# A change to a kernel

A Trainium2 kernel in raw Bass. Each change is traced through the code before it is run; then its result is given, and at the end why.

## The inputs

The reference program's inputs, by name, type and shape:

~~~text
L0_attn_x: float32 [16, 512, 128]
L0_attn_norm1_w: float32 [128]
L0_attn_in_proj_w: float32 [548, 128]
L0_attn_conv_w: float32 [288, 4]
L0_attn_conv_b: float32 [288]
L0_attn_A_log: float32 [4, 16]
L0_attn_dt_bias: float32 [4]
L0_attn_D: float32 [4]
L0_attn_out_proj_w: float32 [128, 256]
L0_attn_norm2_w: float32 [128]
L0_attn_gate_w: float32 [352, 128]
L0_attn_up_w: float32 [352, 128]
L0_attn_down_w: float32 [128, 352]
L0_ffn_weight_q: int8 [128, 128]
L0_ffn_weight_scale: float32 [128]
L0_ffn_bias: float32 [128]
~~~

## The kernel

This version passes the check below. Parts that the changes do not touch are left out, as marked.

~~~python
from contextlib import ExitStack
import numpy as np
import concourse.bass as bass
from concourse import mybir
ALU = mybir.AluOpType
ACT = mybir.ActivationFunctionType
AX = mybir.AxisListType
F32 = mybir.dt.float32
BF16 = mybir.dt.bfloat16
I8 = mybir.dt.int8
I32 = mybir.dt.int32
P = 128
NB, SEQ = 16, 512
BP = 2
PAIRS = NB // BP
T = BP * SEQ
NT = T // P
CB = SEQ // P
NH, DH, NS = 4, 64, 16
DI = NH * DH
NF = 352
FT = [128, 128, 96]
SUB = 32
NSUB = P // SUB
TAPS = 4
BCW = T // 4
# ... lines 27 to 30 left out
SEM_DMA = 16
C_CW, C_CB, C_BCW, C_BCB, C_D, C_DTB, C_ALOG, C_N1, C_N2 = 0, 8, 10, 14, 15, 17, 18, 19, 20
N_COLS = 21
R_ID, R_ONES, R_MASK, R_ALOG, R_WS, R_BIAS, R_SEL = 0, 1, 2, 3, 4, 5, 6
N_ROWS = 7
HL = P // BP
MID, OWN, NR = 4, 20, 24
def reused(engine, sem, n):
    if not (isinstance(n, int) and n == 0):
        engine.wait_ge(sem, n)
def build(nc, x, w_in, w_rep, w_gu, w_out, w_down, w_q, cols, rows, out):
    x_t = x.rearrange("b (c p) d -> (b c) p d", p=P)
    out_t = out.rearrange("b (c p) d -> (b c) p d", p=P)
    with ExitStack() as ctx:
# ... lines 45 to 52 left out
        wgu = sb("wgu", [P, 2, NF])
        wo = sb("wo", [P, 2, P])
        wd = sb("wd", [P, 3, P])
        wq8 = sb("wq8", [P, P // 4], I32)
        wq = sb("wq", [P, P], BF16)
        col = sb("col", [P, N_COLS])
        row = sb("row", [P, N_ROWS, P])
# ... lines 60 to 69 left out
        xa = sb("xa", [P, NT, P])
        xf = sb("xf", [P, NT, P])
# ... lines 72 to 82 left out
        xqT = sb("xqT", [P, 2, T], BF16)
# ... lines 84 to 115 left out
        hnT = sb("hnT", [P, T])
        sg = sb("sg", [P, T])
        ff = sb("ff", [P, 3, T])
        g = sb("g", [P, NT, P])
        res = sb("res", [P, NT, P])
        W0 = ps("W0", [P, T])
        W1 = ps("W1", [P, T])
        W2 = ps("W2", [P, T])
        X = ps("X", [P, SEQ])
        Xc = X[:, 0:DH * (CB - 1)].rearrange("p (d j) -> p d j", j=CB - 1)
        Y = ps("Y", [P, SEQ])
# ... lines 127 to 146 left out
        (keT_mm, keT_ready, g_mm, gs_ready, within_mm, ku_mm, state, o_mm, skip_added, yg_ready, out_mm, h_ready,
         h_sq, h_rstd, hn_ready, hnT_mm, hnT_ready, gu_mm, gsilu, ff_ready, down_mm,
         gq_mm, g_scaled, g_wscaled, g_bias, g_ready, s_ready, sg_done, part_ready, res_ready) = sems(
# ... lines 150 to 152 left out
        ident = row[:, R_ID, :]
        first_loads = [(col[:], cols), (row[:, 0:R_SEL], rows[:, 0:R_SEL]), (win[:], w_in), (wrep[:], w_rep), (wq8[:], w_q)]
        later_loads = [(row[:, R_SEL:], rows[:, R_SEL:]), (wgu[:], w_gu), (wo[:], w_out), (wd[:], w_down)]
        FIRST = SEM_DMA * len(first_loads)
        LATER = SEM_DMA * len(later_loads)
        POOL_SET_FIRST = 9
        def c(k, n=1):
# ... lines 160 to 165 stand in the diff
                stage(k, k % 2)
        def has_cur(k):
            return not isinstance(k, int) or k >= 0
        def has_next(k):
            return not isinstance(k, int) or k + 1 < PAIRS
        def has_norm(k):
            return not isinstance(k, int) or k + 2 < PAIRS
        def has_load(k):
            return not isinstance(k, int) or k + 3 < PAIRS
        def chunks(a):
            return a.rearrange("p (c t) -> p c t", t=P) if len(a.shape) == 2 else a.rearrange("p b (c t) -> p (b c) t", t=P)
        @block.sync
        def _(sp_):
            def tokens(t, q, first=0, n=NT):
                return t[bass.ds(q * NT + first, n)].rearrange("c p d -> p c d")
# ... lines 181 to 193 left out
            def stage(k, par):
                n = k + 1
                if has_cur(k):
                    reused(sp_, res_ready, 2 * k)
                    sp_.dma_start(xf[:], tokens(x_t, k)).then_inc(xf_in, SEM_DMA)
                if has_next(k):
                    sp_.wait_ge(rx_ready, n + 1)
                    lanes(rt, rx, lambda a, phase: a, rt_in)
                    sp_.wait_ge(k_parts, n + 1)
                    lanes(kc, kk, lambda a, phase: a[:, 1 - phase].rearrange("p (c t) -> p c t", t=P), kc_in)
                    sp_.wait_ge(q_parts, n + 1)
                    lanes(qf, qq, lambda a, phase: a[:, phase].rearrange("p (c t) -> p c t", t=P), qf_in)
                if has_load(k):
# ... lines 207 to 216 stand in the diff
            nc.gpsimd.memset(mhalf[:], -0.5).then_inc(pool_set, 1)
            nc.gpsimd.memset(eps[:, 0, :], 1e-5).then_inc(pool_set, 1)
            nc.gpsimd.memset(eps[:, 1, :], 1e-6).then_inc(pool_set, 1)
            nc.gpsimd.memset(hx[:, :, P:], float(np.sqrt(P * 1e-6))).then_inc(pool_set, 1)
# ... lines 221 to 225 left out
            def norm_factors(m):
                pool.wait_ge(mean_var, NT * (m + 1))
                TT(st[:, 0, :], mv[:, :, 1], eps[:, 0, :], ALU.add).then_inc(rstd_t, 1)
                pool.wait_ge(rstd_t, m + 1)
                TT(st[:, 1, :], st[:, 0, :], mhalf[:], ALU.pow).then_inc(rstd, 1)
                pool.wait_ge(rstd, m + 1)
                TT(st[:, 2, :], st[:, 1, :], st[:, 1, :], ALU.mult).then_inc(r1_t, 1)
                pool.wait_ge(r1_t, 3 * m + 1)
                TT(st[:, 3, :], st[:, 2, :], mv[:, :, 1], ALU.mult).then_inc(r1_t, 1)
                pool.wait_ge(r1_t, 3 * m + 2)
                TT(st[:, 3, :], st[:, 3, :], eps[:, 1, :], ALU.add).then_inc(r1_t, 1)
                pool.wait_ge(r1_t, 3 * m + 3)
                TT(st[:, 4, :], st[:, 3, :], mhalf[:], ALU.pow).then_inc(r1, 1)
            def factors_of_h(k, b):
# ... lines 240 to 245 stand in the diff
                n = k + 1
                if not has_cur(k):
                    norm_factors(k + 2)
                if has_next(k):
                    pool.wait_ge(big_ready, n + 1)
                    reused(pool, q_c, n)
# ... lines 252 to 254 left out
                    TT(ekq[:, 0].rearrange(sub, t=SUB), big[:, :, 0:P].rearrange(sub, t=SUB), own, ALU.subtract).then_inc(own_diff, 1)
                    TT(ekq[:, 1].rearrange(sub, t=SUB), own, big[:, :, 1:].rearrange(sub, t=SUB), ALU.subtract).then_inc(own_diff, 1)
# ... lines 257 to 259 left out
                    TT(mid_to_end, mids.unsqueeze(3).broadcast_to([P, CB, NSUB, NSUB]),
                       ends.unsqueeze(2).broadcast_to([P, CB, NSUB, NSUB]), ALU.subtract).then_inc(block_diff, 1)
                    TT(rx[:, :, 0:MID], big[:, :, 0:1].broadcast_to([P, CB, NSUB]), ends, ALU.subtract).then_inc(block_diff, 1)
                    pool.wait_ge(block_diff, 4 * n + 2)
                    TT(rx[:, :, OWN:], starts, mids, ALU.subtract).then_inc(block_diff, 1)
# ... lines 265 to 270 stand in the diff
                if has_next(k):
                    blocks = "p c (k t) -> p c k t"
                    pool.wait_ge(rt_in, LANES_IN * (n + 1))
                    pool.wait_ge(kc_in, LANES_IN * (n + 1))
                    reused(pool, keT_mm, 2 * n)
                    to_end = rt[:, :, MID + NSUB - 1:OWN:NSUB].unsqueeze(3).broadcast_to([P, NT, NSUB, SUB])
                    TT(ke[:].rearrange(blocks, t=SUB), kc[:].rearrange(blocks, t=SUB), to_end, ALU.mult).then_inc(ke_ready, 1)
# ... lines 278 to 280 left out
                    TT(q0b, qf[:].rearrange(blocks, t=SUB), rt[:, :, OWN:].unsqueeze(3).broadcast_to([P, NT, NSUB, SUB]), ALU.mult).then_inc(qa_ready, 1)
                    pool.wait_ge(qa_ready, n + 1)
                    reused(pool, g_mm, 2 * NH * n)
                    for i in range(NSUB - 1):
                        later = rt[:, :, MID + NSUB * i + i:MID + NSUB * i + NSUB - 1]
                        TT(qc[:, :, i, SUB * (i + 1):].rearrange(blocks, t=SUB), q0b[:, :, i + 1:, :],
                           later.unsqueeze(3).broadcast_to([P, NT, NSUB - 1 - i, SUB]), ALU.mult).then_inc(qc_ready, 1)
                    pool.wait_ge(qc_ready, 3 * (n + 1))
# ... lines 289 to 308 stand in the diff
                        TT(res[:, cc], g[:, cc], xf[:, cc], ALU.add).then_inc(res_ready, 1)
            stages(stage)
        @block.tensor
        def _(pe):
            mm, transpose = nc.tensor.matmul, nc.tensor.transpose
            def project_sequence(W, w, par, b):
                return mm(W[:, SEQ * b:SEQ * b + SEQ], w, xrT[:, par, b, TAPS - 1:], start=True, stop=True)
            def project(W, w, par, sem):
                for b in range(BP):
                    i_ = project_sequence(W, w, par, b)
                i_.then_inc(sem, 1)
            def spread_bc(W, sel, which):
                for j in range(4):
                    b, half = divmod(j, 2)
                    i_ = mm(W[HL * b:HL * b + HL, SEQ * half + BCW * which:SEQ * half + BCW * which + BCW],
                            sel[32 * j:32 * j + 32, :], bcn[32 * j:32 * j + 32, :], start=True, stop=True)
                i_.then_inc(rep_mm, 1)
            def front_tokens(m, W):
                pe.wait_ge(xr_ready, m + 1)
                for b in range(BP):
                    for j in range(CB * b, CB * b + CB):
                        i_ = transpose(W[:, P * j:P * j + P], xr[:, j, :], ident)
                    i_.then_inc(xrT_mm, 1)
            def front_bc(m, par):
                for j in range(4):
# ... lines 334 to 336 left out
                    i_ = mm(Y[32 * j:32 * j + 32, 0:BCW + TAPS - 1], win[:, 2 * DI:2 * DI + 2 * NS],
                            xrT[:, par, b, t0:t0 + BCW + TAPS - 1], start=True, stop=True)
                i_.then_inc(bc_mm, 1)
            def front_dt(m, par):
                for b in range(BP):
                    i_ = mm(X[HL * b:HL * b + HL, :], wrep[:], xrT[:, par, b, TAPS - 1:], start=True, stop=True)
                i_.then_inc(dt_mm, 1)
            def u_to_tokens(half, n, par, W):
                for j in range(CB):
                    for c_ in range(2):
                        t0 = (half * CB + j) * P
                        i_ = transpose(W[:, DI * j + P * c_:DI * j + P * c_ + P], u[:, par, c_, t0:t0 + P], ident)
                i_.then_inc(uT_mm, 1)
            def keys_to_tokens(k, b):
                for j in range(CB - 1):
                    i_ = transpose(Y[:, P * j:P * j + P], ke[:, CB * b + j, :], ident)
                i_.then_inc(keT_mm, 1)
            def scores(k, b, c_):
                W = (W1, W2)[c_]
                last = [None, None]
                for j in range(CB):
                    for i in range(NSUB):
                        s0 = SUB * i
                        for e in range(2):
                            r = slice(32 * (2 * c_ + e), 32 * (2 * c_ + e) + 32)
                            last[e] = mm(W[s0:s0 + SUB, SEQ * e + P * j + s0:SEQ * e + P * j + P],
                                         kc[r, CB * b + j, s0:s0 + SUB], qc[r, CB * b + j, i, s0:], start=True, stop=True)
                last[0].then_inc(g_mm, 1)
                last[1].then_inc(g_mm, 1)
            def state_terms(k, b):
                pe.wait_ge(keT_ready, 2 * k + b + 1)
                pe.wait_ge(uT_ready, 2 * k + 2)
                reused(pe, state, 2 * k + b)
                for j in range(CB - 1):
                    for hh in range(NH):
                        i_ = mm(Xc[32 * hh:32 * hh + 32, :, j],
                                keT[:, j, 32 * hh:32 * hh + 32], uT[:, CB * b + j, DH * hh:DH * hh + DH],
                                start=True, stop=True)
                i_.then_inc(ku_mm, 1)
            def outputs_within(k, b, c_):
                if b:
                    pe.wait_ge(skip_added, 4 * k + c_ + 1)
                pe.wait_ge(gs_ready, NH * (2 * k + b) + 2 * c_ + 2)
                for j in range(CB):
                    for e in range(2):
                        hh = 2 * c_ + e
                        i_ = mm(W0[DH * e:DH * e + DH, SEQ * c_ + P * j:SEQ * c_ + P * j + P],
                                uT[:, CB * b + j, DH * hh:DH * hh + DH], gs[:, hh, P * j:P * j + P], start=(j == 0),
                                stop=(j == 0), skip_group_check=True)
                i_.then_inc(within_mm, 1)
            def outputs_from_state(k, b):
                pe.wait_ge(q0_ready, k + 1)
                pe.wait_ge(state, 2 * k + b + 1)
                for j in range(1, CB):
                    for e in range(2):
                        for c_ in range(2):
                            r = slice(32 * (2 * c_ + e), 32 * (2 * c_ + e) + 32)
                            i_ = mm(W0[DH * e:DH * e + DH, SEQ * c_ + P * j:SEQ * c_ + P * j + P], sbd[r, :, j - 1],
                                    q0[r, CB * b + j, :], start=False, stop=True, skip_group_check=True)
                i_.then_inc(o_mm, 2)
            def output_projection(k, par, b):
                W = (Y, W0)[b]
                for j in range(CB):
                    for c_ in range(2):
# ... lines 401 to 411 stand in the diff
                w = FT[f]
                return mm(W[0:w, SEQ * b:SEQ * b + SEQ], wgu[:, which, P * f:P * f + w], hnT[:, SEQ * b:SEQ * b + SEQ],
                          start=True, stop=True)
            def gate_up(k, W, which, f):
                for b in range(BP):
                    if which == 0 and f == 0:
                        pe.wait_ge(hnT_ready, 2 * k + b + 1)
                    i_ = gate_up_sequence(k, W, which, f, b)
                i_.then_inc(gu_mm, 1)
            def normalised_to_features(k, W, b):
                pe.wait_ge(hn_ready, 2 * k + b + 1)
                for j in range(CB):
                    i_ = transpose(W[:, P * j:P * j + P], hn[:, CB * b + j, :], ident)
                i_.then_inc(hnT_mm, 1)
            def down(k, b):
                for j in range(CB * b, CB * b + CB):
                    for f in range(3):
                        w = FT[f]
# ... lines 430 to 458 stand in the diff
            pe.wait_ge(ones_set, 1)
            keep_busy(W0[:, 0:SEQ], 9)
            pe.wait_ge(scaled_first, 2)
            pe.wait_ge(act_set, 6)
            pe.wait_ge(pool_set, POOL_SET_FIRST)
            def z_last(n, par, b, W):
                mm(W, win[:, P:DI], xrT[:, par, b, TAPS - 1:], start=True, stop=True).then_inc(z_mm, 1)
# ... lines 466 to 469 left out
            def sum_squares(n):
                pe.wait_ge(bc_sq, n + 1)
                mm(Y[:, 0:BCW], row[:, R_ONES, :], bcs[:], start=True, stop=True).then_inc(ss_mm, 1)
            def quantised_to_features(n):
                pe.wait_ge(xq_ready, n + 1)
                pe.wait_ge(ss_ln, 4 * n + 1)
                for j in range(NT):
                    i_ = transpose(Yb[:, P * j:P * j + P], xq[:, j, :], identb[:])
                i_.then_inc(xqT_mm, 1)
# ... lines 479 to 482 left out
            def first_stage():
# ... lines 484 to 508 left out
                keys_to_tokens(0, 0)
                pe.wait_ge(uT_ready, 1)
                parts_in_place(0)
                scores(0, 0, 0)
            def stage(k, par):
                n, nxt = k + 1, 1 - par
                has_n = has_next(k)
# ... lines 516 to 530 stand in the diff
                reused(pe, s_ready, 2 * k)
                outputs_within(k, 0, 0)
# ... lines 533 to 545 stand in the diff
                outputs_within(k, 1, 1)
                pe.wait_ge(keT_ready, 2 * k + 2)
# ... lines 548 to 562 stand in the diff
                pe.wait_ge(yg_ready, 4 * k + 4)
                output_projection(k, par, 1)
                pe.wait_ge(q_c, n + 1)
                project(W2, win[:, 0:P], nxt, z_mm)
                pe.wait_ge(h_ready, 2 * k + 2)
                normalised_to_features(k, W0[:, 0:SEQ], 0)
                pe.wait_ge(state, 2 * k + 2)
# ... lines 570 to 577 left out
                pe.wait_ge(gsilu, 3 * k + 1)
# ... lines 579 to 581 left out
                pe.wait_ge(ff_ready, 3 * k + 1)
                gate_up(k, W2, 1, 1)
                pe.wait_ge(gsilu, 3 * k + 2)
                gate_up(k, W0, 0, 2)
                quantised_branch(k, par, 1)
                pe.wait_ge(ff_ready, 3 * k + 2)
                gate_up(k, W2, 1, 2)
# ... lines 589 to 594 stand in the diff
                pe.wait_ge(u_ready, 2 * n + 2)
# ... lines 596 to 601 stand in the diff
                    front_dt(k + 2, par)
                parts_in_place(n)
                pe.wait_ge(uT_ready, 2 * n + 2)
                pe.wait_ge(gsilu, 3 * k + 3)
                down(k, 0)
                scores(n, 0, 0)
                down(k, 1)
            stages(stage)
        @block.scalar
        def _(act):
            A = nc.scalar.activation
# ... lines 613 to 620 left out
            def evacuate_keys(k, b):
                act.wait_ge(keT_mm, 2 * k + b + 1)
                reused(act, ku_mm, 2 * k + b)
                A(keT[:], chunks(Y[:, 0:P * (CB - 1)]), ACT.Copy).then_inc(keT_ready, 1)
            def evacuate_u(n, half, W):
                act.wait_ge(uT_mm, 2 * n + half + 1)
                A(uT[:, CB * half:CB * half + CB, :], W[:].rearrange("p (c d) -> p c d", d=DI), ACT.Copy).then_inc(uT_ready, 1)
            def squares(k, b):
                act.wait_ge(h_ready, 2 * k + b + 1)
                for j in range(CB * b, CB * b + CB):
                    A(hnx[:, j, :], hx[:, j, :], ACT.Square, accum_out=hst[:, 0, j:j + 1]).then_inc(h_sq, 1)
            def evacuate_hnT(k, W, b):
                act.wait_ge(hnT_mm, 2 * k + b + 1)
                A(hnT[:, SEQ * b:SEQ * b + SEQ], W, ACT.Copy).then_inc(hnT_ready, 1)
# ... lines 635 to 643 stand in the diff
                A(ekq[:], ekq[:], ACT.Exp, scale=0.5).then_inc(own_exp, 1)
            def block_decays(n):
                act.wait_ge(block_diff, 4 * (n + 1))
                A(rx[:], rx[:], ACT.Exp, scale=0.5).then_inc(rx_ready, 1)
            def chunk_decays(n):
                act.wait_ge(rt_in, LANES_IN * (n + 1))
                reused(act, state, 2 * n)
                over = rt[:, :, NSUB - 1].rearrange("p (b j) -> p b j", j=CB)[:, :, 1:CB - 1]
                A(rho[:, :, :, 1:], over.unsqueeze(2).broadcast_to([P, BP, DH, CB - 2]), ACT.Copy).then_inc(rho_ready, 1)
# ... lines 653 to 701 left out
            def half_angles(n):
                act.preload_act_table_set("trig_and_small")
                act.wait_ge(atan_in, n + 1)
                A(sr[:], sr[:], ACT.Arctan).then_inc(atan, 1)
# ... lines 706 to 729 left out
            def first_stage():
# ... lines 731 to 754 left out
                for b in range(BP):
                    silu_z_last(0, b, W0[:, SEQ * b:SEQ * b + SEQ])
                evacuate_u(0, 0, W1)
# ... lines 758 to 768 stand in the diff
                    norms_of_bc(n)
                    evacuate_quantised(n, nxt)
                evacuate_keys(k, 1)
                if has_n:
                    own_decays(n)
                    block_decays(n)
                    half_angles(n)
# ... lines 776 to 801 stand in the diff
                evacuate_hnT(k, W0[:, 0:SEQ], 0)
                silu_z(n, W2)
                evacuate_hnT(k, W0[:, SEQ:T], 1)
                gate(0)
                silu_z_last(n, 0, X[:])
                silu_z_last(n, 1, Y[:])
# ... lines 808 to 814 left out
                scale_quantised(k, par, 1)
                place_own_queries(n)
                evacuate_keys(n, 0)
                silu_u(n, nxt, 1)
                if has_norm(k):
                    front_tokens(k + 2, par, W0)
                evacuate_u(n, 0, W1)
# ... lines 822 to 832 stand in the diff
            V = nc.vector
            def token_stats(m):
                dve.wait_ge(xa_in, SEM_DMA * (m + 1))
                reused(dve, mean_var, NT * m)
                for j in range(NT):
                    V.bn_stats(bst[:, j, :], xa[:, j, :]).then_inc(stats, 1)
                reused(dve, r1, m)
# ... lines 840 to 870 left out
            def convolve(n, par, c_, W, taps=range(TAPS - 1)):
                dve.wait_ge(u_tap, 2 * n + c_ + 1)
                for i in taps:
# ... lines 874 to 877 left out
                    V.scalar_tensor_tensor(uv, W[:].rearrange("p (b t) -> p b t", b=BP)[:, :, 0:SEQ - sh],
                                           c(C_CW + TAPS * c_ + i), uv, ALU.mult, ALU.add).then_inc(u_conv, 1)
            mask2 = row[:, R_MASK, :].unsqueeze(1).broadcast_to([P, 2 * CB, P])
            def mask_scores(k, b, c_):
                if b or not isinstance(k, int) or k > 0:
                    dve.wait_ge(within_mm, 4 * k + 2 * b - 1 + c_)
                dve.wait_ge(g_mm, NH * (2 * k + b) + 2 * c_ + 2)
                V.tensor_tensor(gs[:, 2 * c_:2 * c_ + 2, :].rearrange("p e (c t) -> p (e c) t", t=P),
                                chunks((W1, W2)[c_][:]), mask2, ALU.mult).then_inc(gs_ready, 2)
            def advance_state(k, b):
                dve.wait_ge(ku_mm, 2 * k + b + 1)
                dve.wait_ge(rho_ready, k + 1)
                reused(dve, o_mm, 2 * (2 * k + b))
# ... lines 891 to 899 stand in the diff
            def gate_outputs(k, par, b):
                tt = slice(SEQ * b, SEQ * b + SEQ)
                for c_ in range(2):
                    if b == 0:
                        dve.wait_ge(sz_ready, 3 * k + 2 * c_ + 1)
                    dve.wait_ge(skip_added, 2 * (2 * k + b) + c_ + 1)
                    V.tensor_tensor(u[:, par, c_, tt], u[:, par, c_, tt], sz[:, c_, tt], ALU.mult).then_inc(yg_ready, 1)
            def add_mixer(k, par, b):
                cc = slice(CB * b, CB * b + CB)
                dve.wait_ge(out_mm, 2 * k + b + 1)
                if b == 0:
                    reused(dve, sg_done, 2 * k)
                V.tensor_tensor(h[:, cc], chunks((Y[:], W0[:, 0:SEQ])[b]), xn[:, par, cc], ALU.add).then_inc(h_ready, 1)
            def add_down(k, b):
                cc = slice(CB * b, CB * b + CB)
# ... lines 915 to 921 left out
            def rms_normalise_h(k, b):
                dve.wait_ge(h_rstd, 2 * k + b + 1)
                cc = slice(CB * b, CB * b + CB)
                V.tensor_tensor(hn[:, cc], h[:, cc], hst[:, 1, cc].unsqueeze(2).broadcast_to([P, CB, P]),
                                ALU.mult).then_inc(hn_ready, 1)
# ... lines 927 to 940 left out
            def front(m):
                dve.wait_ge(bc_tap, m + 1)
                for i in range(TAPS - 1):
                    if i:
                        dve.wait_ge(bc_conv, 3 * m + i)
                    V.scalar_tensor_tensor(bc[:], Y[:, i:i + BCW], c(C_BCW + i), bc[:], ALU.mult, ALU.add).then_inc(bc_conv, 1)
                dve.wait_ge(dt_mm, m + 1)
                V.tensor_scalar(dt[:], X[:], c(C_DTB), 40.0, ALU.add, ALU.min).then_inc(sp_min, 1)
# ... lines 949 to 954 stand in the diff
                flat = "p c t -> p (c t)"
                def feed(f):
# ... lines 957 to 964 stand in the diff
                    for j in range(CB):
                        i_ = V.tensor_tensor_scan(big[:, j, 1:], ones[:, 0:P], lg[:, P * j:P * j + P], 0.0, ALU.mult, ALU.add)
                    i_.then_inc(big_ready, 1)
                def half_angles():
                    dve.wait_ge(sr_steps, 3 * n + 3)
                    V.scalar_tensor_tensor(sr[:], dt[:], omega[:], sr[:], ALU.mult, ALU.mult).then_inc(atan_in, 1)
                def normalise_bc():
                    dve.wait_ge(ss_ln, 4 * n + 4)
                    reused(dve, rep_mm, 2 * n)
                    V.tensor_tensor(bcn[:], bc[:], bcs[:], ALU.mult).then_inc(bcn_ready, 1)
# ... lines 975 to 1009 left out
                if not cur:
# ... lines 1011 to 1025 left out
                    V.scalar_tensor_tensor(rk[:], th[:], -1.0, th[:], ALU.mult, ALU.max).then_inc(fabs, 1)
# ... lines 1027 to 1031 left out
                    convolve(0, 0, 1, W2)
                    front(1)
                    token_scales(1, 1)
                    token_stats(2)
                    quantise(1, 1)
                    mask_scores(0, 0, 0)
# ... lines 1038 to 1076 stand in the diff
                angle_fractions()
                add_skip(k, par, 1)
                gate_outputs(k, par, 1)
                add_mixer(k, par, 0)
                key_base(W2)
                query_base(W2)
                add_mixer(k, par, 1)
# ... lines 1084 to 1159 left out
~~~

## The check

Each version is built for the chip and then run in the instruction-level simulator with its race detector on. The run must end, and the outputs must be finite and agree with the reference within bounds. A version can fail by a data race, a semaphore race, a deadlock, NaN or inf, wrong values, a read of memory that it has not written, or a refusal by the build. The simulator fills memory that was never written with NaN and refuses most reads of bytes that still belong to an earlier tile. The race detector takes semaphore waits and drains, with what follows from them, as order. Queue order serves between TensorE's matmuls and transposes, except in the row-tile case below; on another engine it does not order a compute instruction's write after an earlier compute instruction's read, whatever the distance. It also counts as data races, when nothing orders them, two engines on one PSUM bank and 32-partition quadrant, reads included; two matmuls from different row tiles of one tiling mode into one bank and quadrant; and two Pool instructions in which different Q7 cores both read or both write the same 16 partitions, the cores being counted from each operand's start partition. A wait on an engine's compute instruction covers its earlier compute instructions. Most reads of SBUF or PSUM bytes last written under another tensor's name are refused, padding included.

## Change 1, to the kernel above

~~~diff
--- before.py
+++ after.py
@@ -160,6 +160,10 @@
             return col[:, k:k + n]
         qc = qcb[:, :, 0:NSUB * P].rearrange("p c (i t) -> p c i t", t=P)
         q_own = qcb[:].rearrange("p c (i t) -> p c i t", t=P + SUB)[:, :, :, 0:SUB]
+        def g_of(k):
+            return xa if k == PAIRS - 1 else g
+        gate_place = (W1[:, 0:SEQ], W1[:, SEQ:T], W0[:, SEQ:T])
+        up_place = (W2[:, 0:SEQ], W2[:, SEQ:T], X[:])
         block = ctx.enter_context(nc.Block())
         def stages(stage):
             for k in range(-1, PAIRS):
@@ -207,10 +211,16 @@
                     load_x(k + 3)
                 if has_cur(k):
                     for b in range(BP):
+                        if not has_next(k) and b:
+                            for i in range(2):
+                                sp_.wait_ge(res_ready, 2 * k + 2 + i)
+                                c0 = CB + i * CB // 2
+                                sp_.dma_start(tokens(out_t, k, c0, CB // 2), res[:, c0:c0 + CB // 2]).then_inc(out_done, SEM_DMA)
+                            continue
                         sp_.wait_ge(res_ready, 2 * k + b + 1)
                         sp_.dma_start(tokens(out_t, k, CB * b, CB), res[:, CB * b:CB * b + CB]).then_inc(out_done, SEM_DMA)
             stages(stage)
-            sp_.wait_ge(out_done, SEM_DMA * BP * PAIRS)
+            sp_.wait_ge(out_done, SEM_DMA * (BP * PAIRS + 1))
         @block.gpsimd
         def _(pool):
             TT = nc.gpsimd.tensor_tensor
@@ -240,6 +250,27 @@
                 js = slice(CB * b, CB * b + CB)
                 pool.wait_ge(h_sq, NT * k + CB * b + CB)
                 TT(hst[:, 1, js], hst[:, 0, js], mhalf[:, js], ALU.pow).then_inc(h_rstd, 1)
+            def scale_and_bias(k):
+                gk = g_of(k)
+                pool.wait_ge(g_scaled, NT * (k + 1))
+                TT(gk[:], gk[:], row[:, R_WS, :].unsqueeze(1).broadcast_to([P, NT, P]), ALU.mult).then_inc(g_wscaled, 1)
+                pool.wait_ge(g_wscaled, k + 1)
+                TT(gk[:], gk[:], row[:, R_BIAS, :].unsqueeze(1).broadcast_to([P, NT, P]), ALU.add).then_inc(g_bias, 1)
+            def last_stage(k):
+                scale_and_bias(k)
+                for b in range(BP):
+                    cc = slice(CB * b, CB * b + CB)
+                    factors_of_h(k, b)
+                    pool.wait_ge(g_ready, k + 1)
+                    pool.wait_ge(xf_in, SEM_DMA * (k + 1))
+                    pool.wait_ge(out_done, SEM_DMA * BP * k)
+                    if b == 0:
+                        pool.wait_ge(yg_ready, 4 * k + 4)
+                    else:
+                        pool.wait_ge(hn_ready, 2 * k + 2)
+                    TT(res[:, cc], xa[:, cc], h[:, cc], ALU.mult).then_inc(sg_done, 1)
+                    pool.wait_ge(sg_done, 2 * k + b + 1)
+                    TT(res[:, cc], res[:, cc], xf[:, cc], ALU.add).then_inc(part_ready, 1)
             pool.wait_ge(pool_set, 3)
             norm_factors(0)
             def stage(k, par):
@@ -265,6 +296,9 @@
                     nc.gpsimd.tensor_scalar(rx[:, :, MID:OWN], rx[:, :, MID:OWN], 0.0, None, ALU.min).then_inc(block_diff, 1)
                     if has_cur(k) and has_norm(k):
                         norm_factors(k + 2)
+                if not has_next(k):
+                    last_stage(k)
+                    return
                 if has_cur(k):
                     for b in range(BP):
                         factors_of_h(k, b)
@@ -289,20 +323,12 @@
                     TT(q0b[:, :, 1:, :], q0b[:, :, 1:, :], rt[:, :, 0:NSUB - 1].unsqueeze(3).broadcast_to([P, NT, NSUB - 1, SUB]),
                        ALU.mult).then_inc(q0_ready, 1)
                 if has_cur(k):
-                    pool.wait_ge(g_scaled, NT * (k + 1))
-                    TT(g[:], g[:], row[:, R_WS, :].unsqueeze(1).broadcast_to([P, NT, P]), ALU.mult).then_inc(g_wscaled, 1)
-                    pool.wait_ge(g_wscaled, k + 1)
-                    TT(g[:], g[:], row[:, R_BIAS, :].unsqueeze(1).broadcast_to([P, NT, P]), ALU.add).then_inc(g_bias, 1)
+                    scale_and_bias(k)
                     pool.wait_ge(g_ready, k + 1)
                     pool.wait_ge(xf_in, SEM_DMA * (k + 1))
                     reused(pool, out_done, SEM_DMA * BP * k)
                     for b in range(BP):
                         cc = slice(CB * b, CB * b + CB)
-                        if not has_next(k):
-                            TT(res[:, cc], g[:, cc], h[:, cc], ALU.mult).then_inc(sg_done, 1)
-                            pool.wait_ge(sg_done, 2 * k + b + 1)
-                            TT(res[:, cc], res[:, cc], xf[:, cc], ALU.add).then_inc(part_ready, 1)
-                            continue
                         pool.wait_ge(s_ready, 2 * k + b + 1)
                         TT(g[:, cc], g[:, cc], h[:, cc], ALU.mult).then_inc(sg_done, 1)
                         pool.wait_ge(sg_done, 2 * k + b + 1)
@@ -401,11 +427,11 @@
                         i_ = mm(W[:, P * j:P * j + P], u[:, par, c_, SEQ * b + P * j:SEQ * b + P * j + P], wo[:, c_, :],
                                 start=(c_ == 0), stop=(c_ == 1))
                 i_.then_inc(out_mm, 1)
-            def quantised_branch(k, par, b):
-                if b:
+            def quantised_branch(k, par, b, W=Y):
+                if b and W is Y and has_next(k):
                     pe.wait_ge(g_scaled, NT * k + CB)
                 for j in range(CB):
-                    i_ = mm(Y[:, P * j:P * j + P], xqT[:, par, SEQ * b + P * j:SEQ * b + P * j + P], wq[:],
+                    i_ = mm(W[:, P * j:P * j + P], xqT[:, par, SEQ * b + P * j:SEQ * b + P * j + P], wq[:],
                             start=True, stop=True)
                 i_.then_inc(gq_mm, 1)
             def gate_up_sequence(k, W, which, f, b):
@@ -430,29 +456,62 @@
                         i_ = mm(W0[:, P * j:P * j + P], ff[0:w, f, P * j:P * j + P], wd[0:w, f, :],
                                 start=(f == 0), stop=(f == 2))
                 i_.then_inc(down_mm, 1)
-            def last_feed_forward(k, par):
+            def last_stage(k, par):
+                scores(k, 0, 1)
+                pe.wait_ge(g_scaled, NT * k + CB)
+                state_terms(k, 0)
+                pe.wait_ge(s_ready, 2 * k)
+                outputs_within(k, 0, 0)
+                outputs_within(k, 0, 1)
+                outputs_from_state(k, 0)
+                scores(k, 1, 0)
+                pe.wait_ge(keT_ready, 2 * k + 1)
+                pe.wait_ge(g_scaled, NT * (k + 1))
+                keys_to_tokens(k, 1)
+                scores(k, 1, 1)
+                state_terms(k, 1)
+                pe.wait_ge(yg_ready, 4 * k + 2)
+                output_projection(k, par, 0)
+                outputs_within(k, 1, 0)
+                outputs_within(k, 1, 1)
+                outputs_from_state(k, 1)
                 pe.wait_ge(state, 2 * k + 2)
-                quantised_branch(k, par, 1)
                 normalised_to_features(k, X[:], 0)
                 pe.wait_ge(hnT_ready, 2 * k + 1)
-                gate_up_sequence(k, W1, 1, 0, 0)
-                gate_up_sequence(k, W2, 0, 1, 0)
-                pe.wait_ge(h_ready, 2 * k + 2)
-                gate_up_sequence(k, W0, 0, 0, 0)
-                normalised_to_features(k, X[:], 1)
+                pe.wait_ge(gs_ready, NH * (2 * k + 2))
+                def half(W, which, f, b):
+                    i_ = mm(W[0:FT[f], :], wgu[:, which, P * f:P * f + FT[f]], hnT[:, SEQ * b:SEQ * b + SEQ], start=True, stop=True)
+                    i_.then_inc(gu_mm, 1)
+                def gate_half(f, b):
+                    if b:
+                        pe.wait_ge(gsilu, 3 * k + f + 1)
+                    half(gate_place[f], 0, f, b)
+                def up_half(f, b):
+                    if b:
+                        pe.wait_ge(ff_ready, 3 * k + f + 1)
+                    half(up_place[f], 1, f, b)
+                gate_half(0, 0)
+                up_half(0, 0)
+                pe.wait_ge(yg_ready, 4 * k + 4)
+                output_projection(k, par, 1)
+                gate_half(1, 0)
+                up_half(1, 0)
+                gate_half(2, 0)
+                up_half(2, 0)
+                normalised_to_features(k, Y[:], 1)
                 pe.wait_ge(hnT_ready, 2 * k + 2)
-                for W, which, f in ((W0, 0, 0), (W1, 1, 0), (W2, 0, 1)):
-                    gate_up_sequence(k, W, which, f, 1).then_inc(gu_mm, 1)
-                pe.wait_ge(gsilu, 3 * k + 1)
-                gate_up(k, W0, 1, 1)
-                pe.wait_ge(gsilu, 3 * k + 2)
-                gate_up(k, W2, 0, 2)
-                pe.wait_ge(ff_ready, 3 * k + 1)
-                for b in range(BP):
-                    gate_up_sequence(k, W1, 1, 2, b).then_inc(gu_mm, 1)
-                for b in range(BP):
-                    pe.wait_ge(ff_ready, 3 * k + 3 + b)
-                    down(k, b)
+                for f in range(3):
+                    gate_half(f, 1)
+                    up_half(f, 1)
+                down(k, 0)
+                pe.wait_ge(ff_ready, 3 * k + 6)
+                for i in range(2):
+                    for j in range(CB // 2 * i, CB // 2 * i + CB // 2):
+                        for f in range(3):
+                            w = FT[f]
+                            i_ = mm((Y[:], W1[:])[i][:, P * j:P * j + P], ff[0:w, f, SEQ + P * j:SEQ + P * j + P], wd[0:w, f, :],
+                                    start=(f == 0), stop=(f == 2))
+                    i_.then_inc(down_mm, 1)
             def keep_busy(W, n):
                 for _ in range(n):
                     mm(W, ones[:, 0:P], ones[:], start=True, stop=True)
@@ -516,15 +575,16 @@
                 if not has_cur(k):
                     first_stage()
                     return
-                if has_n:
-                    pe.wait_ge(xrT_ready, 2 * n + 2)
-                    if k == 0:
-                        pe.wait_ge(keT_ready, 1)
-                        pe.wait_ge(uT_ready, 2)
-                    sum_squares(n)
+                if not has_n:
+                    last_stage(k, par)
+                    return
+                pe.wait_ge(xrT_ready, 2 * n + 2)
+                if k == 0:
+                    pe.wait_ge(keT_ready, 1)
+                    pe.wait_ge(uT_ready, 2)
+                sum_squares(n)
                 scores(k, 0, 1)
-                if has_n:
-                    pe.wait_ge(dt_ready, n + 1)
+                pe.wait_ge(dt_ready, n + 1)
                 state_terms(k, 0)
                 if k == 0:
                     pe.wait_ge(sz_ready, 3)
@@ -533,13 +593,9 @@
                 scores(k, 1, 0)
                 outputs_within(k, 0, 1)
                 scores(k, 1, 1)
-                if has_n:
-                    quantised_to_features(n)
+                quantised_to_features(n)
                 outputs_from_state(k, 0)
-                if has_n:
-                    pe.wait_ge(xqT_ready, n + 1)
-                else:
-                    pe.wait_ge(keT_ready, 2 * k + 1)
+                pe.wait_ge(xqT_ready, n + 1)
                 keys_to_tokens(k, 1)
                 outputs_within(k, 1, 0)
                 state_terms(k, 1)
@@ -548,15 +604,6 @@
                 pe.wait_ge(yg_ready, 4 * k + 2)
                 output_projection(k, par, 0)
                 outputs_from_state(k, 1)
-                if not has_n:
-                    pe.wait_ge(h_ready, 2 * k + 1)
-                    quantised_branch(k, par, 0)
-                    pe.wait_ge(state, 2 * k + 2)
-                    keep_busy(X[:], 2)
-                    pe.wait_ge(yg_ready, 4 * k + 4)
-                    output_projection(k, par, 1)
-                    last_feed_forward(k, par)
-                    return
                 pe.wait_ge(gs_ready, NH * (2 * k + 2))
                 decays_to_compact(n, W2)
                 project(W1, win[:, DI:DI + P], nxt, u_mm)
@@ -589,6 +636,8 @@
                 pe.wait_ge(ke_ready, n + 1)
                 pe.wait_ge(g_scaled, NT * (k + 1))
                 keys_to_tokens(n, 0)
+                if not has_next(n):
+                    quantised_branch(n, nxt, 0, X)
                 if has_norm(k):
                     pe.wait_ge(gsilu, 3 * k + 3)
                     front_tokens(k + 2, W0)
@@ -596,6 +645,9 @@
                 u_to_tokens(0, n, nxt, W1)
                 pe.wait_ge(ff_ready, 3 * k + 3)
                 u_to_tokens(1, n, nxt, W2)
+                if not has_next(n):
+                    pe.wait_ge(keT_ready, 2 * n + 1)
+                    quantised_branch(n, nxt, 1)
                 if has_norm(k):
                     pe.wait_ge(keT_ready, 2 * n + 1)
                     front_bc(k + 2, par)
@@ -635,9 +687,10 @@
             def scale_quantised(k, par, b):
                 act.wait_ge(gq_mm, 2 * k + b + 1)
                 if b == 0:
-                    reused(act, res_ready, 2 * k)
+                    reused(act, res_ready, 2 * k if has_next(k) else 0)
+                W = X if b == 0 and not has_next(k) else Y
                 for j in range(CB):
-                    A(g[:, CB * b + j, :], Y[:, P * j:P * j + P], ACT.Copy,
+                    A(g_of(k)[:, CB * b + j, :], W[:, P * j:P * j + P], ACT.Copy,
                       scale=xscl[:, par, CB * b + j:CB * b + j + 1]).then_inc(g_scaled, 1)
             def own_decays(n):
                 act.wait_ge(own_diff, 2 * (n + 1))
@@ -758,11 +811,35 @@
                 evacuate_u(0, 1, W2)
                 evacuate_keys(0, 0)
                 softplus(1)
+            def silu_g(k):
+                act.wait_ge(g_bias, k + 1)
+                A(g_of(k)[:], g_of(k)[:], ACT.Silu).then_inc(g_ready, 1)
+            def last_stage(k):
+                def gate_half(f, b):
+                    w = FT[f]
+                    act.wait_ge(gu_mm, 6 * k + 6 * b + 2 * f + 1)
+                    if f or b:
+                        act.wait_ge(ff_ready, 3 * k + 3 * b + f - (0 if f else 2))
+                    A(sg[0:w, SEQ * b:SEQ * b + SEQ], gate_place[f][0:w, :], ACT.Silu).then_inc(gsilu, 1)
+                evacuate_keys(k, 1)
+                silu_g(k)
+                squares(k, 0)
+                evacuate_hnT(k, X[:], 0)
+                gate_half(0, 0)
+                squares(k, 1)
+                gate_half(1, 0)
+                gate_half(2, 0)
+                evacuate_hnT(k, Y[:], 1)
+                for f in range(3):
+                    gate_half(f, 1)
             def stage(k, par):
                 n, nxt = k + 1, 1 - par
                 has_n = has_next(k)
                 if not has_cur(k):
                     first_stage()
+                    return
+                if not has_n:
+                    last_stage(k)
                     return
                 if has_n:
                     root_of_steps(n)
@@ -776,26 +853,11 @@
                     sines(n, True)
                     chunk_decays(n)
                 squares(k, 0)
-                def silu_g():
-                    act.wait_ge(g_bias, k + 1)
-                    A(g[:], g[:], ACT.Silu).then_inc(g_ready, 1)
                 def gate(f):
                     w = FT[f]
                     act.wait_ge(gu_mm, 6 * k + (1, 3, 5)[f])
                     reused(act, ff_ready, 3 * k + f)
-                    A(sg[0:w, :], (W0 if has_n or f == 0 else W2)[0:w, :], ACT.Silu).then_inc(gsilu, 1)
-                if not has_n:
-                    scale_quantised(k, par, 0)
-                    evacuate_hnT(k, X[:], 0)
-                    squares(k, 1)
-                    scale_quantised(k, par, 1)
-                    act.preload_act_table_set("silu_and_others")
-                    evacuate_hnT(k, X[:], 1)
-                    gate(0)
-                    silu_g()
-                    gate(1)
-                    gate(2)
-                    return
+                    A(sg[0:w, :], W0[0:w, :], ACT.Silu).then_inc(gsilu, 1)
                 act.preload_act_table_set("silu_and_others")
                 squares(k, 1)
                 last_tap(n, 0, nxt)
@@ -822,11 +884,14 @@
                 evacuate_u(n, 1, W2)
                 if has_norm(k):
                     front_tap(k + 2)
-                    silu_g()
+                    silu_g(k)
                     silu_bc(k + 2)
                     softplus(k + 2)
                 else:
-                    silu_g()
+                    silu_g(k)
+                if not has_next(n):
+                    scale_quantised(n, nxt, 0)
+                    scale_quantised(n, nxt, 1)
             stages(stage)
         @block.vector
         def _(dve):
@@ -891,9 +956,9 @@
                 flat = "p d j -> p (d j)"
                 V.tensor_tensor_scan(sbd[:].rearrange(flat), rho[:, b].rearrange(flat), X[:, 0:DH * (CB - 1)], 0.0, ALU.mult,
                                      ALU.add).then_inc(state, 1)
-            def add_skip(k, par, b):
+            def add_skip(k, par, b, cs=range(2)):
                 tt = slice(SEQ * b, SEQ * b + SEQ)
-                for c_ in range(2):
+                for c_ in cs:
                     dve.wait_ge(o_mm, 2 * (2 * k + b) + c_ + 1)
                     V.scalar_tensor_tensor(u[:, par, c_, tt], u[:, par, c_, tt], c(C_D + c_), W0[:, SEQ * c_:SEQ * c_ + SEQ],
                                            ALU.mult, ALU.add).then_inc(skip_added, 1)
@@ -949,6 +1014,42 @@
             def steps(m):
                 dve.wait_ge(sp_ln, m + 1)
                 V.scalar_tensor_tensor(dt[:], X[:], c(C_DTB), dt[:], ALU.add, ALU.max).then_inc(dt_ready, 1)
+            def last_stage(k, par):
+                def feed_half(f, b):
+                    w, tt = FT[f], slice(SEQ * b, SEQ * b + SEQ)
+                    dve.wait_ge(gu_mm, 6 * k + 6 * b + 2 * f + 2)
+                    dve.wait_ge(gsilu, 3 * k + 3 * b + f + 1)
+                    V.tensor_tensor(ff[0:w, f, tt], sg[0:w, tt], up_place[f][0:w, :], ALU.mult).then_inc(ff_ready, 1)
+                def result(first, n, W, done):
+                    cc = slice(first, first + n)
+                    dve.wait_ge(down_mm, done)
+                    V.tensor_tensor(xa[:, cc], W, xa[:, cc], ALU.mult).then_inc(s_ready, 1)
+                    dve.wait_ge(s_ready, done)
+                    V.tensor_tensor(res[:, cc], res[:, cc], xa[:, cc], ALU.add).then_inc(res_ready, 1)
+                mask_scores(k, 0, 1)
+                advance_state(k, 0)
+                add_skip(k, par, 0)
+                gate_outputs(k, par, 0)
+                mask_scores(k, 1, 0)
+                mask_scores(k, 1, 1)
+                advance_state(k, 1)
+                add_mixer(k, par, 0)
+                add_skip(k, par, 1, range(1))
+                rms_normalise_h(k, 0)
+                add_skip(k, par, 1, range(1, 2))
+                gate_outputs(k, par, 1)
+                feed_half(0, 0)
+                add_mixer(k, par, 1)
+                feed_half(1, 0)
+                rms_normalise_h(k, 1)
+                feed_half(2, 0)
+                for f in range(3):
+                    feed_half(f, 1)
+                dve.wait_ge(part_ready, 1)
+                result(0, CB, chunks(W0[:, 0:SEQ]), 2 * k + 1)
+                dve.wait_ge(part_ready, 2)
+                for i in range(2):
+                    result(CB + i * CB // 2, CB // 2, chunks((Y[:], W1[:])[i][:, P * i * CB // 2:P * (i + 1) * CB // 2]), 2 * k + 2 + i)
             def stage(k, par):
                 n, nxt = k + 1, 1 - par
                 cur, has_n = has_cur(k), has_next(k)
@@ -957,8 +1058,7 @@
                     w = FT[f]
                     dve.wait_ge(gu_mm, 6 * k + (2, 4, 6)[f])
                     dve.wait_ge(gsilu, 3 * k + f + 1)
-                    W = W2 if has_n else (W1, W0)[f]
-                    V.tensor_tensor(ff[0:w, f, :], sg[0:w, :], W[0:w, :], ALU.mult).then_inc(ff_ready, 1)
+                    V.tensor_tensor(ff[0:w, f, :], sg[0:w, :], W2[0:w, :], ALU.mult).then_inc(ff_ready, 1)
                 def sum_decays():
                     dve.wait_ge(lg_ready, n + 1)
                     reused(dve, block_diff, 4 * n)
@@ -1038,39 +1138,18 @@
                     steps(1)
                     round_quantised(1)
                     return
+                if not has_n:
+                    last_stage(k, par)
+                    return
                 mask_scores(k, 0, 1)
                 advance_state(k, 0)
-                if has_n:
-                    sum_decays()
+                sum_decays()
                 mask_scores(k, 1, 0)
-                if has_n:
-                    half_angles()
+                half_angles()
                 mask_scores(k, 1, 1)
                 add_skip(k, par, 0)
                 gate_outputs(k, par, 0)
                 advance_state(k, 1)
-                if not has_n:
-                    add_mixer(k, par, 0)
-                    add_skip(k, par, 1)
-                    gate_outputs(k, par, 1)
-                    rms_normalise_h(k, 0)
-                    add_mixer(k, par, 1)
-                    rms_normalise_h(k, 1)
-                    feed(0)
-                    feed(1)
-                    dve.wait_ge(gsilu, 3 * k + 3)
-                    for b in range(BP):
-                        w, tt = FT[2], slice(SEQ * b, SEQ * b + SEQ)
-                        dve.wait_ge(gu_mm, 6 * k + 6 + b)
-                        V.tensor_tensor(ff[0:w, 2, tt], sg[0:w, tt], W1[0:w, tt], ALU.mult).then_inc(ff_ready, 1)
-                    for b in range(BP):
-                        cc = slice(CB * b, CB * b + CB)
-                        dve.wait_ge(down_mm, 2 * k + b + 1)
-                        dve.wait_ge(part_ready, b + 1)
-                        V.tensor_tensor(g[:, cc], chunks(W0[:])[:, cc], g[:, cc], ALU.mult).then_inc(s_ready, 1)
-                        dve.wait_ge(s_ready, 2 * k + b + 1)
-                        V.tensor_tensor(res[:, cc], res[:, cc], g[:, cc], ALU.add).then_inc(res_ready, 1)
-                    return
                 normalise_bc()
                 key_steps()
                 angles()
~~~

### Trace

1. The diff, hunk by hunk.
- `g_of`, `gate_place`, `up_place`: the last pair (k=7) keeps its branch in `xa`; the gates go to the W1 banks and W0 bank 1, the ups to the W2 banks and X.
- sync: the second half of the last output becomes two DMAs; the final `out_done` count has one more.
- Pool: `scale_and_bias`, `last_stage` (res, xa, h, xf; `sg_done`, `part_ready`).
- PE: `quantised_branch` takes W; new `last_stage`; the k=6 stage runs pair 7's quantised branch into X and Y; `has_n` conditions fold away.
- ACT: `scale_quantised` moves to the end of k=6; new `last_stage`.
- DVE: `add_skip` takes `cs`; new `last_stage`.

2. Constants: PAIRS=8, NT=8, CB=4. W0, W1 and W2 are two banks each; X and Y are one each. Before k=7: `gu_mm` 42, `gsilu` 21, `ff_ready` 21, `down_mm` 14, `s_ready` 14, `res_ready` 14, `g_scaled` 56.

3. Output DMAs: 7*2+1+2 = 17, which matches `SEM_DMA * (BP * PAIRS + 1)` = 272. The waits are on `res_ready` 15, 16, 17. Slices start at chunks 0, 4 and 6 with lengths 4, 2, 2. Pool's wait for 224 needs all 14 earlier DMAs. Could a last-pair DMA fill that count? None starts before `res_ready` 15, which comes after this Pool wait, so the count is unambiguous.

4. Stage k=6, `quantised_branch(n, nxt, 0, X)`. Is X still being read? X held `silu_z_last(n, 0, X[:])`, which ACT runs before `scale_quantised(k, par, 1)`; PE waits `g_scaled` 56, an increment of the latter. A wait on an engine's compute instruction covers its earlier compute instructions, so X is free; DVE's read of X in `advance_state` was closed by `state` 14. For Y, `pe.wait_ge(keT_ready, 2 * n + 1)` (15) follows ACT's read of the keys. Dropping the `g_scaled` wait inside the branch is harmless because its two halves use different banks. `gq_mm` reaches 15 and 16, as `scale_quantised(7, ...)` expects, and `nxt` is pair 7's parity for `xqT` and `xscl`.

5. ACT writing `xa`: is an old reader left? Pair 7 is the last load. `token_stats` reads xa; the other readers are in lines left out. PE waited `xq_ready` 8 for pair 7 before this branch, and ACT waits `gq_mm`, so the printed DVE reads are covered through PE. `reused(act, ..., 0)` drops only a wait that belonged to `g`, which this pair does not touch.

6. PE in k=7, first half. `scores(k, 0, 1)` writes W2, evacuated before `uT_ready` 16. `g_scaled` 60 frees X before `state_terms(k, 0)`. `s_ready` 14 frees W0. `scores(k, 1, 0)` overwrites W1 after `gs_ready` 58; `scores(k, 1, 1)` overwrites W2 after `gs_ready` 60, waited in `outputs_within(k, 0, 1)`. Keys go into Y after `g_scaled` 64. `output_projection(k, par, 0)` writes Y after `keT_ready` 16, waited in `state_terms(k, 1)`. The second `outputs_within` calls wait `skip_added` 29 and 30. `sbd` is rewritten by DVE only after `o_mm` 30.

7. Can the engines block each other here? DVE: mask (0,1), state 15, `add_skip` on `o_mm` 29 and 30, gate, masks on `within_mm` 29 and 30, state 16. Each has its PE source earlier than the PE wait that needs the result. `add_mixer(k, par, 0)` needs `out_mm` 15; `add_skip(..., range(1))` needs `o_mm` 31, delivered by the +2 to 32. `rms_normalise_h(k, 0)` needs `h_rstd` 15: Pool needs `h_sq` 60, which ACT gives after `silu_g`, which needs Pool's `g_bias` 8, which Pool issues first. Pool then waits `yg_ready` 32, after its own `h_rstd` 15. No cycle.

8. Feed-forward, b=0. X for the transpose: `state` 16 precedes. W1 and W2: `gs_ready` 64 precedes. `gu_mm` gives gate f the value 43+2f and up f 44+2f; ACT and DVE wait on exactly these. `sg` half 0 for f=0 has no `ff_ready` wait: does stage 6's DVE read of `sg` precede it? PE waited `ff_ready` 21 before `u_to_tokens(1, n, nxt, W2)`, and ACT waits `gu_mm` 43, so yes. For f=1 and f=2 ACT waits `ff_ready` 22 and 23, as the shared half requires. W0 bank 1 and the projection into bank 0 come after `yg_ready` 32, which covers both `add_skip` reads. X is free for `up_half(2, 0)` by `hnT_ready` 15.

9. Middle of the chain: DVE does `feed_half(0, 0)`, then `add_mixer` on `out_mm` 16, and only then `feed_half(1, 0)`. ACT does gate (0,0), `squares(k, 1)` on `h_ready` 16, then gate (1,0). PE's projection waits only `yg_ready` 32. `rms_normalise_h(k, 1)` needs `h_rstd` 16, from Pool after `h_sq` 64; Pool's later wait for `hn_ready` 16 stands after that factor is issued. This sequence drains.

10. b=1: the transposes overwrite Y after `hn_ready` 16, which is behind DVE's read of Y in `add_mixer(k, par, 0)`. Each gate bank is rewritten after `gsilu` 22, 23, 24 and each up bank after `ff_ready` 22, 23, 24. ACT's f=0 waits 21+3+0-2 = 22 and writes the untouched upper `sg` half; f=1 and f=2 wait 25 and 26, the upper-half feeds. DVE's `gu_mm` waits are 50, 52, 54 and its `gsilu` waits 25, 26, 27.

11. Down. `down(k, 0)` has no wait of its own: `up_half(2, 1)` waited `ff_ready` 24, so all three lower halves exist, and W0 bank 0 was read by `add_mixer(1)` before `hn_ready` 16. ACT may still read W0 bank 1, a different bank, which by the Trainium skill's PSUM page is no collision. After `ff_ready` 27, Y (read by ACT before `hnT_ready` 16) and W1 bank 0 (read by ACT's gate before `gsilu` 25, which DVE awaited) are free. Pieces: Y columns 0–255, W1 columns 256–511; DVE's slices `P * i * CB // 2` are 0 and 256, the same. `down_mm` is 15, 16, 17.

12. `result`: it writes `xa` after `part_ready` 1 or 2, and Pool issues those after its reads of the same chunks, with `sg_done` 15 or 16 waited in between. `s_ready` 15, 16, 17 is waited by DVE itself before the second operation. Pool's `res` write is behind `out_done` 224; `xf` is behind `xf_in` 128. The TT inputs are SBUF, and each DVE operation has one PSUM input. No space is added.

13. Unchanged pairs: `feed` kept W2 and `gate` kept W0, their old `has_n` choices; the removed `else` waits belonged only to k=7. ACT's removed table preload is a hint at most in value terms, since the skill's ScalarE page says the compiler places a load before every activation that needs one.

14. Weighing: the riskiest new access is pair 7's branch in X and `xa` while stage 6 finishes. The waits on `g_scaled` 56 and 60, and `gq_mm` behind `xq_ready`, close it for the printed readers. What remains uncertain is an unprinted reader of `xa` or X. The counts match and no cycle was found, so the version is expected to pass.

Verdict before the run: it passes the check (chance of passing: 88 in 100).

### Result

The version passed the check. It also gave the right result on a Trainium2 chip.

## Why change 1 passed

A near version failed with a data race:

~~~text
PsumBankConflict: PSUM bank conflict (core 0): DVE READ(Y) and the earlier PE WRITE(Y) both use PSUM bank 7, partitions 0-31, and nothing orders them: the earlier instruction is PE instruction #2705 and engine DVE is only synchronized with PE instructions through #2699.
Prior Instruction I-3859 :  PE Matmult out=[dt.float32@Y_set+384:[[512, 128], [1, 128]]] in=[dt.float32@wd_set+256:[[384, 96], [1, 128]], dt.float32@ff_set+2944:[[3072, 96], [1, 128]]] start_tensor_calc=False stop_tensor_calc=True tile_size=(128, 128) tile_position=(0, 0)  update:S[down_mm]++1
[cut]
~~~

From that version to this one:

~~~diff
--- before.py
+++ after.py
@@ -510,5 +510,5 @@
                         for f in range(3):
                             w = FT[f]
-                            i_ = mm(Y[:, P * j:P * j + P], ff[0:w, f, SEQ + P * j:SEQ + P * j + P], wd[0:w, f, :],
+                            i_ = mm((Y[:], W1[:])[i][:, P * j:P * j + P], ff[0:w, f, SEQ + P * j:SEQ + P * j + P], wd[0:w, f, :],
                                     start=(f == 0), stop=(f == 2))
                     i_.then_inc(down_mm, 1)
@@ -1050,5 +1050,5 @@
                 dve.wait_ge(part_ready, 2)
                 for i in range(2):
-                    result(CB + i * CB // 2, CB // 2, chunks(Y[:, P * i * CB // 2:P * (i + 1) * CB // 2]), 2 * k + 2 + i)
+                    result(CB + i * CB // 2, CB // 2, chunks((Y[:], W1[:])[i][:, P * i * CB // 2:P * (i + 1) * CB // 2]), 2 * k + 2 + i)
             def stage(k, par):
                 n, nxt = k + 1, 1 - par
~~~

The easiest break lies in the last down projection. PE issues two pieces, each ending in `i_.then_inc(down_mm, 1)`, and DVE reads the first as soon as its own count arrives. With `(Y[:], W1[:])[i]`, piece 0 lies in Y and piece 1 in bank 0 of W1, so PE writes W1 while DVE reads Y. The matching `(Y[:], W1[:])[i]` in `result` reads the same places.

The near version kept both pieces in Y. DVE's read at i=0 waits `down_mm` 16, which covers PE only through #2699. Piece 1 is 2 chunks by 3 features, 6 matmuls, ending at #2705, the named write: `Y_set+384` is chunk 3, and `update:S[down_mm]` marks a piece's last matmul. The columns differ (0–255 against 256–511), but the bank is one. The reader is likely that first `result`; the message gives no DVE id.

The rule is in the message and in the PSUM page of the Trainium skill: two engines may not access one bank and quadrant together, even at disjoint columns. W1 bank 0 is free because PE waits `ff_ready` 27, behind `gsilu` 25 and ACT's gate read.

The trace in hindsight. The forecast was right. Step 11 decided it: it placed the pieces in Y and W1, showed both banks free and matched DVE's slices. It never asked whether PE's second piece could meet DVE's read of the first, which is the near version's fault, so that risk was closed only implicitly; step 14 named another access as riskiest.

Step 12 is false in "each DVE operation has one PSUM input": the second `tensor_tensor` in `result` reads only `res` and `xa`, so it has none; the true bound is at most one.

Steps 5 and 14 left readers of `xa` or X in left-out lines open; the pass shows no race there in the simulator. Step 2's `g_scaled` 56 holds only as the count of pairs 0 to 6: `scale_quantised(n, nxt, ...)` now stands at the end of ACT's stage 6, so ACT brings it to 64 before its own stage 7. The other recounted values hold: 272 for `out_done`, `gu_mm` 43 to 54, `ff_ready` 22 to 27.

To carry over. When a PSUM result is split so that another engine can read the first piece early, check that the pieces still being written lie in another bank (or quadrant), since disjoint columns of one bank do not separate the engines.
